# A change to a kernel

A Trainium2 kernel in raw Bass. Each change is traced through the code before it is run; then its result is given, and at the end why.

## The inputs

From the reference program:

~~~python
kernel_name = 'mk_adaln_attn_ffn_d1_seqx_r4_95f5b3'
~~~

The reference program's inputs, by name, type and shape:

~~~text
x: float32 [64, 64, 256]
condB_deltat: float32 [64]
itok_B_0_2: int32 [64]
L0_cond_amplitudes: float32 [64]
L0_cond_frequencies: float32 [64]
L0_attn_W_qkv: float32 [768, 256]
L0_attn_W_o: float32 [256, 256]
L0_attn_log_gamma: float32 [16]
L0_cond2_W1: float32 [256, 64]
L0_cond2_b1: float32 [64]
L0_cond2_v: float32 [64]
L0_ffn_clip_x: float32 [1]
L0_ffn_clip_down: float32 [1]
L0_ffn_w_gate: float32 [704, 256]
L0_ffn_w_up: float32 [704, 256]
L0_ffn_w_down: float32 [256, 704]
~~~

## The kernel

This version passes the check below. Parts that the changes do not touch are left out, as marked.

~~~python
from contextlib import ExitStack
import numpy as np
import concourse.bass as bass
from concourse import mybir
ALU = mybir.AluOpType
ACT = mybir.ActivationFunctionType
AX = mybir.AxisListType
F32 = mybir.dt.float32
F32R = mybir.dt.float32r
BF16 = mybir.dt.bfloat16
I32 = mybir.dt.int32
I8 = mybir.dt.int8
P = 128
B, S, D = 64, 64, 256
NH, DK = 16, 16
NA = 64
NI = 704
TOK = B * S
DC = D // P
HC = NH // DC
QR = HC // 2
HW = D // 2
PP = 4
TG = PP * P
G = TOK // TG
NPAIR = TOK // P
IC = -(-NI // P)
LAST = IC - 1
IH = NI - LAST * P
TB = 1024
NB = TOK // TB
U = 2 * LAST + 1
V = LAST + 1
LENT, LENT_LAST = (3, 5), (3,)
DVE_FIRST = (1, 4)
QMAX = 127.0
LN_EPS = 1e-5
NEG = 1e30
TWO_PI = 2.0 * np.pi
# ... lines 40 to 42 left out
ROUND = 1.5 * 2.0**23
RSQRT_SEED = float(0x5F3759DF)
NEWTON = 3
def build(nc, x, x_t, deltat, kinds, amp, freq, w_qkv_t, w_o_t, log_gamma, w1, b1, v, clip_x, clip_down, w_gate, w_up, w_down, out):
# ... lines 47 to 49 left out
    cs_dram = nc.dram_tensor("cs_dram", [2, TOK], F32).ap()
    x1_dram = nc.dram_tensor("x1_dram", [D, TOK], F32).ap()
    x1_u = x1_dram.rearrange("(c p) (n t) -> n p c t", p=P, t=512)
    with ExitStack() as ctx:
        def sb(name, shape, dt=F32):
            return ctx.enter_context(nc.sbuf_tensor(name, shape, dt))
        def sem(name):
            return ctx.enter_context(nc.semaphore(name))
        psum = ctx.enter_context(nc.psum_tensor("psum", [P, 8 * 512], F32))
        bank = [psum[:, 512 * i:512 * i + 512] for i in range(8)]
        arena = sb("arena", [P, NB * U * 512])
        at = [0]
        def carve(n):
            at[0] += n
            return arena[:, at[0] - n:at[0]]
# ... lines 65 to 71 left out
        x1 = [carve(PP * D).rearrange("p (n d) -> p n d", n=PP) for _ in range(2)]
# ... lines 73 to 76 left out
        pn, pT = (carve(PP * S).rearrange("p (q j) -> p q j", q=2) for _ in range(2))
# ... lines 78 to 83 left out
        def span(v):
            return 1024 if v < LAST else 512
        def hid_step(n, v):
            return arena[:, bass.ds(512 * (U * n + 2 * v), span(v))]
# ... lines 88 to 91 left out
        def raw(rows, cols, dt=F32):
            n = rows * cols * (1 if dt == I8 else 4) // 4
            at_raw[0] += n
            return pooled[:, at_raw[0] - n:at_raw[0]].bitcast(dt).rearrange("p (r d) -> p r d", r=rows)
# ... lines 96 to 119 left out
        gT = [sb(f"guT{i}", [P, DC, NI], BF16) for i in range(2)]
        gT5 = [sb(f"guT5{i}", [P, DC, 2, P], BF16) for i in range(2)]
# ... lines 122 to 124 left out
        identb = sb("identb", [P, P], BF16)
# ... lines 126 to 155 left out
        gu_ints = [early_ints[:, i * IC * D:(i + 1) * IC * D].rearrange("p (r d) -> p r d", r=IC) for i in range(2)]
# ... lines 157 to 173 left out
        xl_ok, yl_ok, wl_ok = sem("xl_ok"), sem("yl_ok"), sem("wl_ok")
# ... lines 175 to 186 left out
        s_mm, dec_done, y_mm, yT_ok, o_mm, x1_done = (sem(n) for n in ("s_mm", "dec_done", "y_mm", "yT_ok", "o_mm", "x1_done"))
        x1T_tr, x1T0_ok, x1T1_ok, w1_mm, tanh_ok, sv_mm = (sem(n) for n in ("x1T_tr", "x1T0_ok", "x1T1_ok", "w1_mm", "tanh_ok", "sv_mm"))
        rs_ok, tables_ok = sem("rs_ok"), sem("tables_ok")
        s_sub, ex_ok, p_ok, p_tr, pT_ok, pl_mm, pl_cp, pl_ok = (sem(n) for n in ("s_sub", "ex_ok", "p_ok", "p_tr", "pT_ok", "pl_mm", "pl_cp", "pl_ok"))
        gu_int, gu_tr, gu_ok, d_int, d_tr, dT_ok = (
            sem(n) for n in ("gu_int", "gu_tr", "gu_ok", "d_int", "d_tr", "dT_ok"))
# ... lines 193 to 199 left out
        TRIG, SMALL = 16 * 3, 16 * 8
        S_BANK = [4, 5, 6, 7]
        NS = DC * QR
        Y_BANK = [[bank[4], bank[5]], [bank[6], bank[7]]]
        K_BANK, Q_BANK, V_BANK = bank[0:2], bank[2:4], bank[0:2]
        scratch = bank[0].rearrange("q (i k) -> q i k", k=PP * NH)
        def o_bank(g, h):
            return bank[(1 if g < G - 1 else 2) + h]
        def x1T_bank(c):
            return bank[2:4] if c < G - 1 else bank[0:2]
        def pT_bank(c):
            return bank[2] if c < G - 2 else bank[3]
        def w1_bank(c):
            return bank[3] if c < G - 1 else bank[2]
        def sv_bank(c):
            return bank[2] if c < G - 1 else bank[3]
        def pool_bank(c):
            return bank[0:2] if c < G - 1 else bank[4:6]
        def pool_rows(y, c):
            return y[:, :, TG * c:TG * c + TG].rearrange("q k (p b j) -> q b k p j", b=2, j=S)
        def y_psum(b, half):
            return Y_BANK[half][b][:, 0:D].rearrange("q (c n t) -> q c n t", c=DC, n=2)
        def y_part(y, b, half):
            return y[:, :, :].rearrange("q c (n b t) -> q b c n t", n=PP, b=2)[:, b, :, 2 * half:2 * half + 2, :]
        def gate_bank(v):
            return psum[:, 2048 * (v % 2):2048 * (v % 2) + span(v)]
        def up_bank(v):
            return psum[:, 2048 * (v % 2) + 1024:2048 * (v % 2) + 1024 + span(v)]
        def is_lent(v, last):
            return v in (LENT_LAST if last else LENT)
        def own(n, v, last):
            return (V - len(LENT)) * n + sum(not is_lent(w, last) for w in range(v)) + 1
        def lent(n, v, last):
            return len(LENT) * n + sum(is_lent(w, last) for w in range(v)) + 1
        def made(engine, n, v, last):
            if is_lent(v, last):
                engine.wait_ge(hl_ok, lent(n, v, last))
            else:
                engine.wait_ge(h_ok, own(n, v, last))
        def before(n, v, last):
            return (n, v - 2, last) if v >= 2 else (n - 1, v + V - 2, False)
        @block.sync
        def _(sp):
# ... lines 243 to 251 left out
            for i, w in enumerate((w_gate, w_up)):
                sp.dma_start(raw_gu[i][:, 0:LAST, :], w[0:LAST * P, :].rearrange("(i p) d -> p i d", p=P)).then_inc(ld_gu[i], 16)
                for b in range(2):
                    sp.dma_start(raw_gu[i][IH * b:IH * b + IH, LAST, :], w[LAST * P:NI, :]).then_inc(ld_gu[i], 16)
            sp.dma_start(raw_d, w_down.rearrange("(c p) i -> p c i", p=P)).then_inc(ld_d, 16)
            sp.dma_start(clip[:, 0:1], clip_x.partition_broadcast(P)).then_inc(ld_small, 16)
# ... lines 258 to 263 left out
            sp.dma_start(xres[:, :, :], x_g[0]).then_inc(xres_in, 16)
            def rows(g):
                sp.wait_ge(rot_done, g)
                sp.dma_start(xinT, xt_g[g]).then_inc(xin_in, 16)
            def cosines(g):
                for k in range(2):
                    sp.dma_start(cs_rows[:, k, :], cs_dram[k, bass.ds(TG * g, TG)].partition_broadcast(P)).then_inc(cs_in, 16)
            def residuals(g):
                sp.wait_ge(x1_done, 2 * g)
                sp.dma_start(xres[:, :, :], x_g[g]).then_inc(xres_in, 16)
            def store_x1(c):
                sp.wait_ge(x1T0_ok, c + 1)
                sp.wait_ge(x1T1_ok, c + 1)
                sp.dma_start(x1_u[c], x1T[:, :, :]).then_inc(x1_out, 16)
# ... lines 278 to 308 left out
            def link(ins):
                count[0] += 1
                ins.then_inc(pool_c, 1)
                pool.wait_ge(pool_c, count[0])
# ... lines 313 to 350 left out
            def low_x(g):
                for k in range(DC):
                    pool.wait_ge(xT_ok, DC * g + k + 1)
                    pool.tensor_tensor(xT_lo[:, k, :], xrotT[:, k, :], xT[:, k, :].bitcast(F32), ALU.subtract).then_inc(xl_ok, 1)
            def allowed(c):
                def by_kind(k):
                    return kind[:, k, PP * c:PP * c + PP].unsqueeze(2).to_broadcast([P, PP, S])
                def cols(k):
                    return base[:, k, :].unsqueeze(1).to_broadcast([P, PP, S])
# ... lines 360 to 398 left out
            def multiply(n, last):
                for v in range(V):
                    if is_lent(v, last):
                        pool.wait_ge(up_ok, lent(n, v, last))
                        pool.tensor_tensor(hid_step(n, v), up[:, 0:span(v)], silu_2[:, v % 2, 0:span(v)], ALU.mult).then_inc(hl_ok, 1)
# ... lines 404 to 407 left out
        def _(act):
# ... lines 409 to 420 left out
            def link(ins):
                count[0] += 1
                ins.then_inc(act_c, 1)
                act.wait_ge(act_c, count[0])
            def integers(raw, ints_8, ints, inv, signal):
                for r in range(raw.shape[1]):
                    ins = act.activation(ints_8[:, r, :], raw[:, r, :], ACT.Identity, scale=inv[:, r:r + 1])
                link(ins)
                act.activation(ints, ints_8, ACT.Copy).then_inc(signal, 1)
            def up_weights(c):
                act.wait_ge(gu_tr, DC + c + 1)
                o = bank[6 + c][:, :].bitcast(BF16)
                act.activation(gT[1][:, c, :], o[:, 0:NI], ACT.Copy).then_inc(gu_ok, 1)
                for b in range(2):
                    act.activation(gT5[1][:, c, b, IH * b:IH * b + IH], o[:, LAST * P:NI], ACT.Copy).then_inc(gu_ok, 1)
            def down_weights(part):
                if part == 0:
                    act.wait_ge(d_tr, 1)
                    act.activation(dT[:, 0:4, :], bank[0][:, :].bitcast(BF16), ACT.Copy).then_inc(dT_ok, 1)
                    return
                last_rows = bank[1][:, :].bitcast(BF16)
                act.activation(dT[:, 4, :], last_rows[:, 0:D], ACT.Copy).then_inc(dT_ok, 1)
                for b in range(2):
                    half = slice(IH * b, IH * b + IH)
                    act.activation(dT[half, LAST + b, :], last_rows[half, D:2 * D], ACT.Copy).then_inc(dT_ok, 1)
            def k_copies(g, k):
                act.wait_ge(k_mm, DC * g + k + 1)
                act.activation(ksq[:, k, :], K_BANK[k][:, :], ACT.Square).then_inc(ksq_ok, 1)
                act.activation(kT[:, k, :], K_BANK[k][:, :], ACT.Copy).then_inc(kT_ok, 1)
            def q_copies(g, c):
                act.wait_ge(q_mm, DC * g + c + 1)
                for odd in range(2):
                    act.activation(qblk[:, c, odd, :], Q_BANK[c][:, :], ACT.Identity, scale=pmask[:, odd:odd + 1]).then_inc(q_ok, 1)
            def y_copy(g, half):
                act.wait_ge(y_mm, 2 * g + half + 1)
                for b in range(2):
                    act.activation(y_part(yT, b, half), y_psum(b, half), ACT.Copy).then_inc(yT_ok, 1)
            def next_x(g):
                act.wait_ge(rot_done, g + 1)
                act.wait_ge(v_mm, 2 * g)
                for k in range(DC):
                    act.activation(xT[:, k, :], xrotT[:, k, :], ACT.Copy).then_inc(xT_ok, 1)
            def x1_columns(c, k):
                act.wait_ge(x1T_tr, DC * c + k + 1)
                act.wait_ge(x1_out, 16 * c)
                act.activation(x1T[:, k, :], x1T_bank(c)[k][:, :], ACT.Copy).then_inc((x1T0_ok, x1T1_ok)[k], 1)
            def weights_t(c):
                act.wait_ge(p_tr, c + 1)
                act.activation(pT[:, :, :].rearrange("p q j -> p (q j)"), pT_bank(c)[:, 0:PP * S], ACT.Copy).then_inc(pT_ok, 1)
            def hidden_tanh(c):
                act.wait_ge(w1_mm, c + 1)
                act.activation(tanhT, w1_bank(c)[:, 0:TG // 2], ACT.Tanh, bias=b1_col[:, 0:1]).then_inc(tanh_ok, 1)
            def exponents(c):
                act.wait_ge(s_sub, c + 1)
                act.activation(ex[:, :, :], sm[:, :, :], ACT.Exp).then_inc(ex_ok, 1)
            def pooled_rows(c):
                act.wait_ge(pl_mm, c + 1)
                for b in range(2):
                    if c == G - 1:
                        act.wait_ge(pl_ok, G - 1 + b + 1)
                    act.activation(pool_rows(pooledT, c)[:, b], pool_bank(c)[b].rearrange("q (k p j) -> q k p j", k=DC, j=S),
                                   ACT.Copy).then_inc(pl_cp, 1)
            act.wait_ge(consts, 1)
            act.wait_ge(pmask_ok, 1)
            for k in range(DC):
                act.wait_ge(xT_tr, k + 1)
# ... lines 487 to 496 left out
            for g in range(G):
# ... lines 498 to 521 left out
                if g + 1 < G:
                    k_copies(g + 1, 1)
                    q_copies(g + 1, 0)
                y_copy(g, 1)
                if g == G - 1:
                    weights_t(c)
                    pooled_rows(c)
                if g + 1 < G:
                    q_copies(g + 1, 1)
                if g == 0:
                    act.wait_ge(d_sc_ok, 1)
                    integers(raw_d, d_8, d_ints[:, :, :], d_amax[:, 1, :], d_int)
                if g == 1:
                    act.wait_ge(g_sc_ok[0], 1)
                    integers(raw_gu[0], gu_8[0], gu_ints[0], g_inv[:, 0, :], gu_int)
            x1_columns(G - 1, 0)
            up_weights(0)
            hidden_tanh(G - 1)
            up_weights(1)
            exponents(G - 1)
            down_weights(0)
            weights_t(G - 1)
            down_weights(1)
            act.activation(table[:, :], f_col[:, :], ACT.Silu)
            pooled_rows(G - 1)
            def round_rows(i, k):
                act.activation(q8[:, k, :].rearrange("p (c t) -> p c t", c=DC), pooledT[:, :, bass.ds(512 * i, 512)],
                               ACT.Identity, scale=x_sc[:, 4:5]).then_inc(q8_ok, 1)
            def widen_rows(i, k):
                act.wait_ge(q8_ok, i)
                act.activation(xq[:, :, bass.ds(512 * i, 512)], q8[:, k, :].rearrange("p (c t) -> p c t", c=DC),
                               ACT.Copy).then_inc(xq_ok, 1)
            act.wait_ge(xs_ok, 1)
            round_rows(1, 1)
            widen_rows(1, 1)
            def gates(n, first, last):
                for v in range(V):
                    act.wait_ge(g_mm, V * n + v + 1)
# ... lines 560 to 592 left out
        def _(pe):
            pe.wait_ge(consts, 1)
            def parts(o, n, hi, lo, w_hi, w_lo, low_ready, signal, stationary_w):
                def mm(w, x, k, start=False, stop=False):
                    return pe.matmul(o, w(k), x(k), start=start, stop=stop) if stationary_w else pe.matmul(o, x(k), w(k), start=start, stop=stop)
                for k in range(n):
                    mm(w_hi, hi, k, start=(k == 0))
                    mm(w_lo, hi, k)
                low_ready()
                for k in range(n):
                    last = mm(w_hi, lo, k, stop=(k == n - 1))
                if signal is not None:
                    last.then_inc(signal, 1)
            def scores(g, c):
# ... lines 607 to 609 left out
                for p in range(PP):
                    for b in range(2):
                        t = p * P + b * S
                        for r in range(QR):
# ... lines 614 to 618 left out
                            if p == PP - 1 and b == 1:
                                mm.then_inc(s_mm, 1)
            def values(g, half, i, c):
                if i == 0 and c == 0:
                    pe.wait_ge(v_ok, PP * g + 2 * half + 2)
                    pe.wait_ge(dec_done, NS * g + NS)
                p = 2 * half + i
                at_y = (c * 2 + i) * S
                for odd in range(2):
                    for b in range(2):
                        rows = slice(S * b, S * b + S)
                        for r in range(QR):
                            at_v = (c * QR + r) * 64 + odd * 32
                            last = pe.matmul(Y_BANK[half][b][32 * r:32 * r + 32, at_y:at_y + S], vpad[rows, p, at_v:at_v + 32],
                                             dec[rows, c, r, p, odd * S:odd * S + S], start=(odd == 0), stop=(odd == 1))
                if i == 1 and c == DC - 1:
                    last.then_inc(y_mm, 1)
            def project(g, p):
                pe.wait_ge(yT_ok, 4 * g + 2 * (p // 2) + 2)
                if p == 0 and g < G - 1:
                    pe.wait_ge(kT_ok, DC * (g + 1) + DC)
                elif p == 0:
                    pe.wait_ge(s_sub, g)
                if p == 2 and g < G - 1:
                    pe.wait_ge(q_ok, 2 * DC * (g + 1) + 2)
                tokens = slice(p * P, p * P + P)
                parts(o_bank(g, p // 2)[:, (p % 2) * D:(p % 2) * D + D], DC, lambda c: yT[:, c, tokens], lambda c: yT_lo[:, c, tokens],
                      lambda c: woT[:, c, :], lambda c: woT_lo[:, c, :], lambda: pe.wait_ge(yl_ok, 4 * g + 2 * (p // 2) + 2), o_mm if p % 2 else None, False)
            def pool_tokens(c):
                pe.wait_ge(pT_ok, c + 1)
                for k in range(DC):
                    for p in range(PP):
                        for b in range(2):
                            rows = slice(S * b, S * b + S)
                            at_p = k * TG // 2 + p * S
                            last = pe.matmul(pool_bank(c)[b][:, at_p:at_p + S], x1[c % 2][rows, p, k * P:k * P + P],
                                             pT[rows, p // 2, (p % 2) * S:(p % 2) * S + S], start=True, stop=True)
                last.then_inc(pl_mm, 1)
            def x1_rows(c):
                pe.wait_ge(x1_done, 2 * c + 2)
                if c == G - 1:
                    pe.wait_ge(pl_cp, 2 * (G - 1))
                for k in range(DC):
                    for p in range(PP):
                        last = pe.transpose(x1T_bank(c)[k][:, p * P:p * P + P], x1[c % 2][:, p, k * P:k * P + P], ident[:, :])
                    last.then_inc(x1T_tr, 1)
            def weights_turn(c):
                pe.wait_ge(p_ok, c + 1)
                if c < G - 2:
                    pe.wait_ge(x1T0_ok, c + 2)
                for q in range(2):
                    last = pe.transpose(pT_bank(c)[:, q * P:q * P + P], pn[:, q, :], ident[:, :])
                last.then_inc(p_tr, 1)
            def hidden_layer(c):
                pe.wait_ge(ld_small, SMALL)
                pe.wait_ge(x1T0_ok, c + 1)
                pe.wait_ge(x1T1_ok, c + 1)
                for k in range(DC):
                    for h in range(2):
                        last = pe.matmul(w1_bank(c)[NA * h:NA * h + NA, 0:TG // 2], w1_sb[:, k, :], x1T[:, k, TG // 2 * h:TG // 2 * (h + 1)],
                                         start=(k == 0), stop=(k == DC - 1))
                last.then_inc(w1_mm, 1)
            def score_rows(c):
                pe.wait_ge(v_rep_ok, 2)
                pe.wait_ge(tanh_ok, c + 1)
                for q in range(2):
                    for e in range(2):
                        last = pe.matmul(sv_bank(c)[S * e:S * e + S, q * P:q * P + P], v_rep[:, q, :],
                                         tanhT[:, e * P:e * P + P], start=True, stop=True)
                last.then_inc(sv_mm, 1)
            def keep_clock(times, o, w, rows):
                for _ in range(times):
                    pe.matmul(o, w[:, :], rows, start=True, stop=True)
            def gate_up_weights():
                pe.wait_ge(yl_ok, 4 * G)
                for i in range(2):
                    pe.wait_ge(gu_int, 2)
                    for c in range(DC):
                        o = bank[4 + 2 * i + c][:, :].bitcast(BF16)
                        for k in range(IC):
                            n = P if k < LAST else IH
                            last = pe.transpose(o[:, k * P:k * P + n], gu_ints[i][0:n, k, c * P:c * P + P], identb[0:n, 0:n])
                        last.then_inc(gu_tr, 1)
            def down_weights():
                pe.wait_ge(d_int, 1)
                for k in range(IC):
                    n = P if k < LAST else IH
                    o = bank[0 if k < 4 else 1][:, :].bitcast(BF16)
                    for c in range(DC):
                        a = (k % 4) * D + c * P
                        last = pe.transpose(o[0:n, a:a + P], d_ints[:, c, k * P:k * P + n], identb[:, :])
                        if k == LAST:
                            last = pe.transpose(o[IH:2 * IH, a:a + P], d_ints[:, c, k * P:k * P + n], identb[:, :])
                last.then_inc(d_tr, 1)
            def project_x(g, o, s, j, signal):
                cols = slice(j * P, j * P + P)
                parts(o[j][:, :], DC, lambda k: xT[:, k, :], lambda k: xT_lo[:, k, :], lambda k: wT[:, s, k, cols],
                      lambda k: wT_lo[:, s, k, cols], lambda: pe.wait_ge(xl_ok, DC * g + DC), signal, True)
            def project_half(g, o, s, j, step, signal):
                cols = slice(j * P, j * P + P)
                if step == 0:
                    pe.matmul(o[j][:, :], wT[:, s, 0, cols], xT[:, 0, :], start=True, stop=False)
                    pe.matmul(o[j][:, :], wT_lo[:, s, 0, cols], xT[:, 0, :], start=False, stop=False)
                    pe.matmul(o[j][:, :], wT[:, s, 1, cols], xT[:, 1, :], start=False, stop=False)
                else:
                    pe.matmul(o[j][:, :], wT_lo[:, s, 1, cols], xT[:, 1, :], start=False, stop=False)
                    pe.wait_ge(xl_ok, DC * g + DC)
                    pe.matmul(o[j][:, :], wT[:, s, 0, cols], xT_lo[:, 0, :], start=False, stop=False)
                    pe.matmul(o[j][:, :], wT[:, s, 1, cols], xT_lo[:, 1, :], start=False, stop=True).then_inc(signal, 1)
            def squares(g, k, half=None):
                if half != 1:
                    pe.wait_ge(ksq_ok, DC * g + k + 1)
                    if k == 0:
                        pe.wait_ge(kT_ok, DC * g + 1)
                for p in range(PP) if half is None else range(2 * half, 2 * half + 2):
                    last = pe.matmul(scratch[:, 0, p * NH + k * HC:p * NH + k * HC + HC], ksq[:, k, p * P:p * P + P], hmask[:, :],
                                     start=True, stop=True)
                if k == DC - 1 and half != 0:
                    last.then_inc(var_mm, 1)
            def project_v(g):
                pe.wait_ge(rs_ok, g + 1)
                if g:
                    pe.wait_ge(x1_done, 2 * g - 1)
                for j in range(2):
                    for p in range(2 * j, 2 * j + 2):
                        tokens = slice(p * P, p * P + P)
                        parts(V_BANK[j][:, (p % 2) * D:(p % 2) * D + D], DC, lambda k: xT[:, k, tokens], lambda k: xT_lo[:, k, tokens],
                              lambda k: wT[:, 2, k, :], lambda k: wT_lo[:, 2, k, :], lambda: None,
                              v_mm if p % 2 else None, False)
# ... lines 748 to 765 left out
            for g in range(G):
# ... lines 767 to 783 left out
                if g + 1 < G:
                    values(g, 0, 0, 0)
                    pe.wait_ge(xT_ok, DC * (g + 1) + DC)
                    if g >= 2:
                        pe.wait_ge(pl_cp, 2 * c - 1)
                    project_half(g + 1, K_BANK, 1, 0, 0, k_mm)
                    values(g, 0, 0, 1)
                    project_half(g + 1, K_BANK, 1, 0, 1, k_mm)
                    values(g, 0, 1, 0)
                    if g >= 2:
                        pe.wait_ge(pl_cp, 2 * c)
                    project_half(g + 1, K_BANK, 1, 1, 0, k_mm)
                    values(g, 0, 1, 1)
                    project_half(g + 1, K_BANK, 1, 1, 1, k_mm)
                    values(g, 1, 0, 0)
                    if g:
                        pe.wait_ge(s_sub, g)
                    else:
                        pe.wait_ge(csT_ok, 1)
                    project_half(g + 1, Q_BANK, 0, 0, 0, q_mm)
                    values(g, 1, 0, 1)
                    project_half(g + 1, Q_BANK, 0, 0, 1, q_mm)
                    values(g, 1, 1, 0)
                    project_half(g + 1, Q_BANK, 0, 1, 0, q_mm)
                    values(g, 1, 1, 1)
                    squares(g + 1, 0, 0)
                    project_half(g + 1, Q_BANK, 0, 1, 1, q_mm)
                    squares(g + 1, 0, 1)
                    project(g, 0)
                    squares(g + 1, 1, 0)
                    project(g, 1)
                    squares(g + 1, 1, 1)
                    project(g, 2)
                    project(g, 3)
                else:
                    for half in range(2):
                        for i in range(2):
                            for k in range(DC):
                                values(g, half, i, k)
                    weights_turn(c)
                    pe.wait_ge(pl_cp, 2 * c)
                    pool_tokens(c)
                    for p in range(PP):
                        project(g, p)
            gate_up_weights()
            x1_rows(G - 1)
            hidden_layer(G - 1)
            down_weights()
            score_rows(G - 1)
            keep_clock(8, bank[2], identb, gu_ints[0][:, 0:2, :])
            weights_turn(G - 1)
            keep_clock(3, bank[2], identb, gu_ints[0][:, 0:2, :])
            pe.wait_ge(gu_ok, 12)
            pool_tokens(G - 1)
            def every_row(col, ready, done):
                pe.wait_ge(ready, 1)
                pe.transpose(bank[6][:, 0:P], col.to_broadcast([P, P]), ident[:, :]).then_inc(done, 1)
            pe.wait_ge(gu_ok, 12)
            keep_clock(3, bank[7], identb, gT[0][:, 0, 0:512])
            every_row(x_sc[:, 0:1], xm_ok, xm_all)
            keep_clock(10, bank[7], identb, gT[0][:, 0, 0:512])
            def products(n, first, last):
                for v in range(V):
                    for i, done in ((0, g_mm), (1, u_mm)):
                        o = gate_bank(v) if i == 0 else up_bank(v)
                        if first and v == 0 and i == 0:
                            pe.wait_ge(pl_cp, 2 * G)
                            pe.wait_ge(gu_ok, 12)
                            pe.wait_ge(xq0_ok, 1)
                        elif v == 0 and i == 0:
                            pe.wait_ge(xq_ok, 2 * n + 1)
                        if not (first and v < 2):
                            m, w, in_last = before(n, v, last)
                            if i == 0:
                                pe.wait_ge(silu_ok, V * m + w + 1)
                            elif is_lent(w, in_last):
                                pe.wait_ge(up_ok, lent(m, w, in_last))
                            else:
                                pe.wait_ge(h_ok, own(m, w, in_last))
                        if v < LAST:
                            for half in range(2):
                                if first and v == 0 and i == 0 and half == 1:
                                    pe.wait_ge(xq_ok, 1)
                                for c in range(DC):
                                    mm = pe.matmul(o[:, 512 * half:512 * half + 512], gT[i][:, c, v * P:v * P + P],
                                                   xq[:, c, bass.ds(TB * n + 512 * half, 512)], start=(c == 0), stop=(c == DC - 1))
                        else:
                            for m in range(2 * DC):
                                c, b = m // 2, m % 2
                                mm = pe.matmul(o[:, :], gT5[i][:, c, b, :], xq[:, c, bass.ds(TB * n + 512 * b, 512)],
                                               start=(m == 0), stop=(m == 2 * DC - 1))
                        mm.then_inc(done, 1)
            products(0, True, False)
            with pe.Fori(1, NB - 1) as n:
                products(n, False, False)
            products(NB - 1, False, True)
            def down(n):
                for v in range(V):
                    pe.wait_ge(hq_ok, V * n + v + 1)
                    for half in range(2):
                        u, w = (2 * v + half, v) if v < LAST else (U - 1, LAST + half)
                        for c in range(DC):
                            if v == 0 and n >= 2:
                                pe.wait_ge(fin_ok, 4 * (n - 2) + 2 * half + c + 1)
                            mm = pe.matmul(bank[4 * (n % 2) + 2 * half + c][:, :], dT[:, w, c * P:c * P + P], hid_q[:, U * n + u, 0:512],
                                           start=(v == 0), stop=(v == LAST))
                            if v == LAST:
                                mm.then_inc(d_mm, 1)
            pe.wait_ge(h_ok, own(NB - 1, V - 1, True))
            pe.wait_ge(up_ok, lent(NB - 1, LENT_LAST[-1], True))
            pe.wait_ge(silu_ok, V * NB)
            pe.wait_ge(dT_ok, 4)
            every_row(h_sc[:, 0:1], hm_ok, hm_all)
            for n in range(NB):
                down(n)
        @block.vector
        def _(dve):
            count = [0]
            def link(ins):
                count[0] += 1
                ins.then_inc(dve_c, 1)
                dve.wait_ge(dve_c, count[0])
            dve.memset(v_rep[:, :, :], 0.0).then_inc(dve_c, 1)
            for i in range(2):
                dve.memset(gT5[i][:, :, :, :], 0.0).then_inc(dve_c, 1)
            dve.memset(dT[:, LAST:IC + 1, :], 0.0).then_inc(dve_c, 1)
            count[0] += 4
            dve.wait_ge(ld_lg, 16)
# ... lines 912 to 947 left out
            dve.tensor_tensor(xrot[:, :, 0:HW], rot[:, 0, :, :], rot[:, 1, :, :], ALU.subtract).then_inc(rot_left, 1)
            dve.tensor_tensor(x1[0][:, :, HW:D], right, cos, ALU.mult).then_inc(dve_c, 1)
            count[0] += 2
            dve.wait_ge(dve_c, count[0])
            dve.tensor_tensor(xrot[:, :, HW:D], x1[0][:, :, 0:HW], x1[0][:, :, HW:D], ALU.add).then_inc(rot_done, 1)
            def low_weights(i, w, hi, lo):
                dve.wait_ge(w_ok, i + 1)
                dve.tensor_tensor(lo, w, hi.bitcast(F32), ALU.subtract).then_inc(wl_ok, 1)
# ... lines 956 to 964 left out
                dve.wait_ge(xT_ok, k + 1)
                dve.tensor_tensor(xT_lo[:, k, :], bank[k][:, :], xT[:, k, :].bitcast(F32), ALU.subtract).then_inc(xl_ok, 1)
            link(dve.tensor_tensor(heads, raw_heads, mean[:, :, :].unsqueeze(3).to_broadcast([P, DC, NH, DK]), ALU.subtract))
            dve.tensor_copy(wT[:, 1, :, :], centred).then_inc(wk_ok, 1)
            dve.wait_ge(wk_ok, 1)
            dve.tensor_tensor(wT_lo[:, 1, :, :], centred, wT[:, 1, :, :].bitcast(F32), ALU.subtract).then_inc(wk_ok, 1)
            def gate_weights():
                for c in range(DC):
                    dve.wait_ge(gu_tr, c + 1)
                    o = bank[4 + c][:, :].bitcast(BF16)
                    dve.tensor_copy(gT[0][:, c, :], o[:, 0:NI]).then_inc(gu_ok, 1)
                    for b in range(2):
                        dve.tensor_copy(gT5[0][:, c, b, IH * b:IH * b + IH], o[:, LAST * P:NI]).then_inc(gu_ok, 1)
            low_weights(1, raw_qkv[:, :, 2 * D:3 * D], wT[:, 2, :, :], wT_lo[:, 2, :, :])
            low_weights(2, raw_o, woT[:, :, :], woT_lo[:, :, :])
            def scales(raw, amax, inv, signal):
                link(dve.tensor_reduce(amax, raw, AX.X, ALU.max, apply_absolute_value=True))
                link(dve.tensor_scalar(amax, amax, 1.0 / QMAX, None, ALU.mult))
                dve.reciprocal(inv, amax).then_inc(signal, 1)
            def gu_scales(i):
                dve.wait_ge(ld_gu[i], 16 * 3)
                scales(raw_gu[i], g_sc[:, i, :], g_inv[:, i, :], g_sc_ok[i])
            def down_scales():
                dve.wait_ge(ld_d, 16)
                scales(raw_d, d_amax[:, 0, :], d_amax[:, 1, :], d_sc_ok)
            gu_scales(1)
            def decays(g, c):
                for r in range(QR):
                    dve.wait_ge(s_mm, NS * g + QR * c + r + 1)
                    h = c * HC + 2 * r
                    two_heads = decay[:, h:h + 2, :].rearrange("p h t -> p (h t)").unsqueeze(1).to_broadcast([P, PP, P])
                    dve.tensor_tensor(dec[:, c, r, :, :], bank[S_BANK[r]].rearrange("q (n k) -> q n k", n=PP), two_heads,
                                      ALU.mult).then_inc(dec_done, 1)
            def residual(g, h):
                dve.wait_ge(o_mm, 2 * g + h + 1)
                if h == 0:
                    dve.wait_ge(xres_in, 16 * g + 16)
                two = slice(2 * h, 2 * h + 2)
                dve.tensor_tensor(x1[g % 2][:, two, :], o_bank(g, h).rearrange("q (p d) -> q p d", p=2), xres[:, two, :],
                                  ALU.add).then_inc(x1_done, 1)
            def low_y(g, half):
                for b in range(2):
                    dve.wait_ge(yT_ok, 4 * g + 2 * half + b + 1)
                    dve.tensor_tensor(y_part(yT_lo, b, half), y_psum(b, half), y_part(yT, b, half).bitcast(F32), ALU.subtract).then_inc(yl_ok, 1)
            def kind_flags():
                dve.wait_ge(ld_small, SMALL)
# ... lines 1011 to 1024 left out
            def pooling_setup():
                for h in range(2):
                    rows = slice(NA * h, NA * h + NA)
                    dve.tensor_scalar(v_rep[rows, h, :], ones[rows, 0:S], v_col[rows, 0:1], None, ALU.mult).then_inc(v_rep_ok, 1)
                dve.tensor_copy(identb[:, :], ident[:, :]).then_inc(dve_c, 1)
                count[0] += 1
            N_LINKS = 2 + 3 * NEWTON
            C_LINKS = 5
            def newton(g):
                done = [0]
                def step(ins):
                    done[0] += 1
                    ins.then_inc(attn_c, 1)
                    dve.wait_ge(attn_c, N_LINKS * g + done[0])
                dve.wait_ge(var_mm, g + 1)
                sums, ve, t, seed = (scratch[:, i, :] for i in range(4))
                y = rs[:, :]
                step(dve.tensor_scalar(ve, sums, 1.0 / DK, LN_EPS, ALU.mult, ALU.add))
                step(dve.tensor_scalar(seed.bitcast(I32), ve.bitcast(I32), 1, None, ALU.logical_shift_right))
                step(dve.tensor_scalar(y.bitcast(I32), seed.bitcast(I32), -1.0, RSQRT_SEED, ALU.mult, ALU.add))
                for n in range(NEWTON):
                    step(dve.tensor_tensor(t, ve, y, ALU.mult))
                    step(dve.scalar_tensor_tensor(t, t, -0.5, y, ALU.mult, ALU.mult))
                    last = dve.scalar_tensor_tensor(y, t, 1.5, y, ALU.add, ALU.mult)
                    if n < NEWTON - 1:
                        step(last)
                last.then_inc(rs_ok, 1)
                assert done[0] == N_LINKS
            def scale_v(g, p):
                dve.wait_ge(rs_ok, g + 1)
                dve.wait_ge(v_mm, 2 * g + p // 2 + 1)
                rows = V_BANK[p // 2][:, (p % 2) * D:(p % 2) * D + D].rearrange("q (n o d) -> q n o d", o=2, d=DK)
                slots = vpad[:, p, :].rearrange("q (n s d) -> q n s d", s=4, d=DK)[:, :, 0:4:3, :]
                norm = rs[:, p * NH:p * NH + NH].rearrange("q (n o) -> q n o", o=2).unsqueeze(3).to_broadcast([P, NH // 2, 2, DK])
                dve.tensor_tensor(slots, rows, norm, ALU.mult).then_inc(v_ok, 1)
            def cstep(c, i, ins):
                ins.then_inc(cond_c, 1)
                dve.wait_ge(cond_c, C_LINKS * c + i)
            def softmax_scores(c):
                dve.wait_ge(sv_mm, c + 1)
                dve.wait_ge(masks_on, c + 1)
                cstep(c, 1, dve.tensor_tensor(sm[:, :, :], sv_bank(c)[:, 0:PP * S].rearrange("p (n l) -> p n l", l=S), mask, ALU.add))
                cstep(c, 2, dve.tensor_reduce(sm_c[:, 0, :], sm[:, :, :], AX.X, ALU.max))
                dve.tensor_tensor(sm[:, :, :], sm[:, :, :], sm_c[:, 0, :].unsqueeze(2).to_broadcast([P, PP, S]),
                                  ALU.subtract).then_inc(s_sub, 1)
            def softmax_weights(c):
                dve.wait_ge(ex_ok, c + 1)
                cstep(c, 3, dve.tensor_reduce(sm_c[:, 1, :], ex[:, :, :], AX.X, ALU.add))
                cstep(c, 4, dve.tensor_tensor(sm_c[:, 2, :], sm_c[:, 1, :], cnt[:, PP * c:PP * c + PP], ALU.mult))
                cstep(c, 5, dve.reciprocal(sm_c[:, 3, :], sm_c[:, 2, :]))
                if c:
                    dve.wait_ge(p_tr, c)
                dve.tensor_tensor(pn[:, :, :].rearrange("p q (b l) -> p (q b) l", l=S), ex[:, :, :],
                                  sm_c[:, 3, :].unsqueeze(2).to_broadcast([P, PP, S]), ALU.mult).then_inc(p_ok, 1)
            def largest_rows(c):
                dve.wait_ge(pl_cp, 2 * c + 2)
                dve.tensor_reduce(p_max[:, c:c + 1], pooledT[:, :, TG * c:TG * c + TG], AX.XY, ALU.max,
                                  apply_absolute_value=True).then_inc(pl_ok, 1)
            newton(0)
            for g in range(G):
# ... lines 1085 to 1106 left out
                    gu_scales(0)
                    dve.wait_ge(lg_exp, 2)
                    link(dve.tensor_scalar(clip_s[:, 1, :], clip_s[:, 0, :], 1.0, QMAX, ALU.add, ALU.mult))
                    link(dve.reciprocal(clip_s[:, 2, :], clip_s[:, 1, :]))
                if g + 1 < G:
                    newton(g + 1)
                else:
                    largest_rows(c)
                residual(g, 0)
                residual(g, 1)
            c = G - 1
            dve.wait_ge(x1T_tr, DC * c + DC)
            dve.wait_ge(x1_out, 16 * c)
            dve.tensor_copy(x1T[:, 1, :], x1T_bank(c)[1][:, :]).then_inc(x1T1_ok, 1)
            gate_weights()
            softmax_scores(c)
            softmax_weights(c)
            dve.wait_ge(pl_mm, G)
            for b in range(2):
                dve.tensor_reduce(p_max[:, c + b:c + b + 1], pool_bank(c)[b][:, :], AX.X, ALU.max,
                                  apply_absolute_value=True).then_inc(pl_ok, 1)
            dve.wait_ge(pl_ok, G + 1)
            dve.tensor_reduce(x_sc[:, 0:1], p_max[:, 0:G + 1], AX.X, ALU.max).then_inc(xm_ok, 1)
            dve.wait_ge(xm_all, 1)
            link(dve.tensor_reduce(x_sc[:, 1:2], bank[6][:, 0:P], AX.X, ALU.max))
            link(dve.tensor_tensor(x_sc[:, 3:4], x_sc[:, 1:2], clip_s[:, 2, 0:1], ALU.mult))
# ... lines 1133 to 1138 left out
            def largest(n, v, last):
                made(dve, n, v, last)
                dve.tensor_reduce(h_max[:, bass.ds(n, 1), v:v + 1], hid_step(n, v), AX.X, ALU.max,
                                  apply_absolute_value=True).then_inc(hm_done, 1)
            def hidden(n, last):
                for v in range(V):
                    if not is_lent(v, last):
                        dve.wait_ge(silu_ok, V * n + v + 1)
                        dve.wait_ge(u_mm, V * n + v + 1)
                        dve.tensor_tensor(hid_step(n, v), up_bank(v), silu_2[:, v % 2, 0:span(v)], ALU.mult).then_inc(h_ok, 1)
                    for w in (v - 2, v - 1):
                        if w >= 0 and w == v - (2 if is_lent(w, last) else 1):
                            largest(n, w, last)
                largest(n, V - 1, last)
# ... lines 1153 to 1164 left out
            def squeeze(v):
                dve.tensor_scalar(h8_flat[:, 1024 * v:1024 * v + span(v)], hid_step(0, v), k_col[:, v:v + 1], None, ALU.mult).then_inc(h80_ok, 1)
            def widen(n, v):
                m = span(v) // 512
                if n == 0 and v in DVE_FIRST:
                    dve.wait_ge(h80_ok, DVE_FIRST.index(v) + 1)
                else:
                    dve.wait_ge(h8_ok, V * n + v + 1 - sum(w < v or n > 0 for w in DVE_FIRST))
                dve.tensor_copy(hid_q[:, U * n + 2 * v:U * n + 2 * v + m, 0:512], h8[:, 2 * v:2 * v + m, :]).then_inc(hq_ok, 1)
            def finish(n, i):
                half, c = i // DC, i % DC
                tile = pooledT[:, c, 1024 * n + 512 * half:1024 * n + 512 * half + 512]
                dve.wait_ge(d_mm, 4 * n + i + 1)
                dve.wait_ge(x1_in_ok[2 * n + half], 16)
                dve.scalar_tensor_tensor(tile, bank[4 * (n % 2) + i][:, :], d_col[:, c:c + 1], tile, ALU.mult, ALU.add).then_inc(fin_ok, 1)
# ... lines 1180 to 1194 left out
_INS = {"x": "x", "x_t": "x", "deltat": "condB_deltat", "kinds": "itok_B_0_2", "amp": "L0_cond_amplitudes", "freq": "L0_cond_frequencies",
# ... lines 1196 to 1198 left out
def kernel(**inputs):
# ... lines 1200 to 1205 left out
    for arg, name in _INS.items():
# ... lines 1207 to 1209 left out
        args[arg] = nc.dram_tensor(f"in_{arg}", a.shape, _mybir.dt.from_np(a.dtype), kind="ExternalInput").ap()
    args["out"] = nc.dram_tensor("out_0", (D, TOK), F32, kind="ExternalOutput").ap()
# ... lines 1212 to 1215 left out
~~~

## The check

Each version is built for the chip and then run in the instruction-level simulator with its race detector on. The run must end, and the outputs must be finite and agree with the reference within bounds. A version can fail by a data race, a semaphore race, a deadlock, NaN or inf, wrong values, a read of memory that it has not written, or a refusal by the build. The simulator fills memory that was never written with NaN and refuses most reads of bytes that still belong to an earlier tile.

## Change 1, to the kernel above

~~~diff
--- before.py
+++ after.py
@@ -206,7 +206,7 @@
         def o_bank(g, h):
             return bank[(1 if g < G - 1 else 2) + h]
         def x1T_bank(c):
-            return bank[2:4] if c < G - 1 else bank[0:2]
+            return bank[2:4] if c < G - 1 else bank[4:6]
         def pT_bank(c):
             return bank[2] if c < G - 2 else bank[3]
         def w1_bank(c):
@@ -214,7 +214,7 @@
         def sv_bank(c):
             return bank[2] if c < G - 1 else bank[3]
         def pool_bank(c):
-            return bank[0:2] if c < G - 1 else bank[4:6]
+            return bank[0:2]
         def pool_rows(y, c):
             return y[:, :, TG * c:TG * c + TG].rearrange("q k (p b j) -> q b k p j", b=2, j=S)
         def y_psum(b, half):
@@ -428,7 +428,7 @@
                 link(ins)
                 act.activation(ints, ints_8, ACT.Copy).then_inc(signal, 1)
             def up_weights(c):
-                act.wait_ge(gu_tr, DC + c + 1)
+                act.wait_ge(gu_tr, c + 1)
                 o = bank[6 + c][:, :].bitcast(BF16)
                 act.activation(gT[1][:, c, :], o[:, 0:NI], ACT.Copy).then_inc(gu_ok, 1)
                 for b in range(2):
@@ -477,6 +477,7 @@
                 act.wait_ge(pl_mm, c + 1)
                 for b in range(2):
                     if c == G - 1:
+                        act.wait_ge(pl_mm, G + b)
                         act.wait_ge(pl_ok, G - 1 + b + 1)
                     act.activation(pool_rows(pooledT, c)[:, b], pool_bank(c)[b].rearrange("q (k p j) -> q k p j", k=DC, j=S),
                                    ACT.Copy).then_inc(pl_cp, 1)
@@ -525,7 +526,8 @@
                 y_copy(g, 1)
                 if g == G - 1:
                     weights_t(c)
-                    pooled_rows(c)
+                    down_weights(0)
+                    down_weights(1)
                 if g + 1 < G:
                     q_copies(g + 1, 1)
                 if g == 0:
@@ -539,9 +541,8 @@
             hidden_tanh(G - 1)
             up_weights(1)
             exponents(G - 1)
-            down_weights(0)
+            pooled_rows(G - 2)
             weights_t(G - 1)
-            down_weights(1)
             act.activation(table[:, :], f_col[:, :], ACT.Silu)
             pooled_rows(G - 1)
             def round_rows(i, k):
@@ -646,18 +647,25 @@
                       lambda c: woT[:, c, :], lambda c: woT_lo[:, c, :], lambda: pe.wait_ge(yl_ok, 4 * g + 2 * (p // 2) + 2), o_mm if p % 2 else None, False)
             def pool_tokens(c):
                 pe.wait_ge(pT_ok, c + 1)
-                for k in range(DC):
-                    for p in range(PP):
-                        for b in range(2):
-                            rows = slice(S * b, S * b + S)
-                            at_p = k * TG // 2 + p * S
-                            last = pe.matmul(pool_bank(c)[b][:, at_p:at_p + S], x1[c % 2][rows, p, k * P:k * P + P],
-                                             pT[rows, p // 2, (p % 2) * S:(p % 2) * S + S], start=True, stop=True)
-                last.then_inc(pl_mm, 1)
+                def mm(k, p, b):
+                    rows = slice(S * b, S * b + S)
+                    at_p = k * TG // 2 + p * S
+                    return pe.matmul(pool_bank(c)[b][:, at_p:at_p + S], x1[c % 2][rows, p, k * P:k * P + P],
+                                     pT[rows, p // 2, (p % 2) * S:(p % 2) * S + S], start=True, stop=True)
+                if c < G - 1:
+                    for k in range(DC):
+                        for p in range(PP):
+                            for b in range(2):
+                                last = mm(k, p, b)
+                    last.then_inc(pl_mm, 1)
+                    return
+                for b in range(2):
+                    for k in range(DC):
+                        for p in range(PP):
+                            last = mm(k, p, b)
+                    last.then_inc(pl_mm, 1)
             def x1_rows(c):
                 pe.wait_ge(x1_done, 2 * c + 2)
-                if c == G - 1:
-                    pe.wait_ge(pl_cp, 2 * (G - 1))
                 for k in range(DC):
                     for p in range(PP):
                         last = pe.transpose(x1T_bank(c)[k][:, p * P:p * P + P], x1[c % 2][:, p, k * P:k * P + P], ident[:, :])
@@ -689,19 +697,14 @@
             def keep_clock(times, o, w, rows):
                 for _ in range(times):
                     pe.matmul(o, w[:, :], rows, start=True, stop=True)
-            def gate_up_weights():
-                pe.wait_ge(yl_ok, 4 * G)
-                for i in range(2):
-                    pe.wait_ge(gu_int, 2)
-                    for c in range(DC):
-                        o = bank[4 + 2 * i + c][:, :].bitcast(BF16)
-                        for k in range(IC):
-                            n = P if k < LAST else IH
-                            last = pe.transpose(o[:, k * P:k * P + n], gu_ints[i][0:n, k, c * P:c * P + P], identb[0:n, 0:n])
-                        last.then_inc(gu_tr, 1)
-            def down_weights():
-                pe.wait_ge(d_int, 1)
+            def gate_up_weights(i, c):
+                o = bank[4 + 2 * i + c][:, :].bitcast(BF16)
                 for k in range(IC):
+                    n = P if k < LAST else IH
+                    last = pe.transpose(o[:, k * P:k * P + n], gu_ints[i][0:n, k, c * P:c * P + P], identb[0:n, 0:n])
+                last.then_inc(gu_tr, 1)
+            def down_weights(first):
+                for k in range(first, first + 2):
                     n = P if k < LAST else IH
                     o = bank[0 if k < 4 else 1][:, :].bitcast(BF16)
                     for c in range(DC):
@@ -709,7 +712,8 @@
                         last = pe.transpose(o[0:n, a:a + P], d_ints[:, c, k * P:k * P + n], identb[:, :])
                         if k == LAST:
                             last = pe.transpose(o[IH:2 * IH, a:a + P], d_ints[:, c, k * P:k * P + n], identb[:, :])
-                last.then_inc(d_tr, 1)
+                if first + 2 == IC:
+                    last.then_inc(d_tr, 1)
             def project_x(g, o, s, j, signal):
                 cols = slice(j * P, j * P + P)
                 parts(o[j][:, :], DC, lambda k: xT[:, k, :], lambda k: xT_lo[:, k, :], lambda k: wT[:, s, k, cols],
@@ -801,47 +805,54 @@
                     else:
                         pe.wait_ge(csT_ok, 1)
                     project_half(g + 1, Q_BANK, 0, 0, 0, q_mm)
+                    squares(g + 1, 0, 0)
                     values(g, 1, 0, 1)
                     project_half(g + 1, Q_BANK, 0, 0, 1, q_mm)
+                    squares(g + 1, 0, 1)
                     values(g, 1, 1, 0)
                     project_half(g + 1, Q_BANK, 0, 1, 0, q_mm)
+                    squares(g + 1, 1, 0)
                     values(g, 1, 1, 1)
-                    squares(g + 1, 0, 0)
                     project_half(g + 1, Q_BANK, 0, 1, 1, q_mm)
-                    squares(g + 1, 0, 1)
-                    project(g, 0)
-                    squares(g + 1, 1, 0)
-                    project(g, 1)
                     squares(g + 1, 1, 1)
-                    project(g, 2)
-                    project(g, 3)
+                    for p in range(PP):
+                        project(g, p)
                 else:
                     for half in range(2):
                         for i in range(2):
                             for k in range(DC):
                                 values(g, half, i, k)
+                            if half == 0 and i == 0:
+                                pe.wait_ge(d_int, 1)
+                                pe.wait_ge(pl_cp, 2 * c)
+                            if half == 0 or i == 0:
+                                down_weights(2 * (2 * half + i))
                     weights_turn(c)
-                    pe.wait_ge(pl_cp, 2 * c)
-                    pool_tokens(c)
                     for p in range(PP):
                         project(g, p)
-            gate_up_weights()
+            pe.wait_ge(yl_ok, 4 * G)
+            pe.wait_ge(gu_int, 2)
+            for c in range(DC):
+                gate_up_weights(1, c)
             x1_rows(G - 1)
+            keep_clock(3, bank[7], identb, gu_ints[0][:, 0:2, :])
             hidden_layer(G - 1)
-            down_weights()
+            gate_up_weights(0, 0)
             score_rows(G - 1)
-            keep_clock(8, bank[2], identb, gu_ints[0][:, 0:2, :])
+            gate_up_weights(0, 1)
+            pe.wait_ge(dT_ok, 4)
+            pool_tokens(G - 2)
             weights_turn(G - 1)
             keep_clock(3, bank[2], identb, gu_ints[0][:, 0:2, :])
-            pe.wait_ge(gu_ok, 12)
+            pe.wait_ge(pl_cp, 2 * (G - 1))
             pool_tokens(G - 1)
             def every_row(col, ready, done):
                 pe.wait_ge(ready, 1)
                 pe.transpose(bank[6][:, 0:P], col.to_broadcast([P, P]), ident[:, :]).then_inc(done, 1)
             pe.wait_ge(gu_ok, 12)
-            keep_clock(3, bank[7], identb, gT[0][:, 0, 0:512])
+            keep_clock(5, bank[7], identb, gT[0][:, 0, 0:512])
             every_row(x_sc[:, 0:1], xm_ok, xm_all)
-            keep_clock(10, bank[7], identb, gT[0][:, 0, 0:512])
+            keep_clock(6, bank[7], identb, gT[0][:, 0, 0:512])
             def products(n, first, last):
                 for v in range(V):
                     for i, done in ((0, g_mm), (1, u_mm)):
@@ -968,13 +979,12 @@
             dve.tensor_copy(wT[:, 1, :, :], centred).then_inc(wk_ok, 1)
             dve.wait_ge(wk_ok, 1)
             dve.tensor_tensor(wT_lo[:, 1, :, :], centred, wT[:, 1, :, :].bitcast(F32), ALU.subtract).then_inc(wk_ok, 1)
-            def gate_weights():
-                for c in range(DC):
-                    dve.wait_ge(gu_tr, c + 1)
-                    o = bank[4 + c][:, :].bitcast(BF16)
-                    dve.tensor_copy(gT[0][:, c, :], o[:, 0:NI]).then_inc(gu_ok, 1)
-                    for b in range(2):
-                        dve.tensor_copy(gT5[0][:, c, b, IH * b:IH * b + IH], o[:, LAST * P:NI]).then_inc(gu_ok, 1)
+            def gate_weights(c):
+                dve.wait_ge(gu_tr, DC + c + 1)
+                o = bank[4 + c][:, :].bitcast(BF16)
+                dve.tensor_copy(gT[0][:, c, :], o[:, 0:NI]).then_inc(gu_ok, 1)
+                for b in range(2):
+                    dve.tensor_copy(gT5[0][:, c, b, IH * b:IH * b + IH], o[:, LAST * P:NI]).then_inc(gu_ok, 1)
             low_weights(1, raw_qkv[:, :, 2 * D:3 * D], wT[:, 2, :, :], wT_lo[:, 2, :, :])
             low_weights(2, raw_o, woT[:, :, :], woT_lo[:, :, :])
             def scales(raw, amax, inv, signal):
@@ -1110,19 +1120,19 @@
                     link(dve.reciprocal(clip_s[:, 2, :], clip_s[:, 1, :]))
                 if g + 1 < G:
                     newton(g + 1)
-                else:
-                    largest_rows(c)
                 residual(g, 0)
                 residual(g, 1)
             c = G - 1
             dve.wait_ge(x1T_tr, DC * c + DC)
             dve.wait_ge(x1_out, 16 * c)
             dve.tensor_copy(x1T[:, 1, :], x1T_bank(c)[1][:, :]).then_inc(x1T1_ok, 1)
-            gate_weights()
+            gate_weights(0)
             softmax_scores(c)
+            gate_weights(1)
             softmax_weights(c)
-            dve.wait_ge(pl_mm, G)
+            largest_rows(c - 1)
             for b in range(2):
+                dve.wait_ge(pl_mm, G + b)
                 dve.tensor_reduce(p_max[:, c + b:c + b + 1], pool_bank(c)[b][:, :], AX.X, ALU.max,
                                   apply_absolute_value=True).then_inc(pl_ok, 1)
             dve.wait_ge(pl_ok, G + 1)
~~~

### Trace

1. The hunks, in order.
 - `x1T_bank(G-1)` moves from banks 0-1 to banks 4-5. `pool_bank` is always banks 0-1.
 - ACT `up_weights` waits `gu_tr` at c+1. `pooled_rows(G-1)` adds a `pl_mm` wait of G+b.
 - ACT at g=G-1: `pooled_rows(c)` after `weights_t(c)` becomes `down_weights(0)` and `(1)`. In the tail, `pooled_rows(G-2)` goes between `exponents` and `weights_t(G-1)`.
 - PE `pool_tokens(G-1)` goes bank by bank with two `pl_mm` increments. `x1_rows` loses its `pl_cp` wait.
 - PE `gate_up_weights(i, c)` and `down_weights(first)` are split up.
 - PE main loop: `squares` moves earlier. At g=G-1, `down_weights` sits among `values`, and `pool_tokens(c)` leaves, with its waits on `pl_cp` and, inside, `pT_ok`.
 - PE tail: new order, `pool_tokens(G-2)` added, and a new `keep_clock(3, bank[7], ...)`.
 - DVE: `gate_weights(c)` is split, `largest_rows(c - 1)` moves to the tail, and there are `pl_mm` waits per bank.

2. Constants: TOK=4096, TG=512, G=8, IC=6, LAST=5, IH=64, NS=8. The line that sets c in the loops is left out. `softmax_scores(c)` after `c = G - 1`, with the tail's `G - 2`, fits c=g-1, so c=6 at g=7.

3. `pl_mm` counts: c=0..6 give 7, then b=0 gives 8 and b=1 gives 9. ACT waits 8 and 9, and so does DVE. `pl_ok`: `largest_rows` 0..6 give 7, then 8 and 9. `pooled_rows(7)` waits `G - 1 + b + 1`, which is 8 and 9. `dve.wait_ge(pl_ok, G + 1)` is 9. The counts agree.

4. Can `squares(g + 1, 0, 0)` overwrite K data in bank 0 too soon? It waits `ksq_ok` and `kT_ok` for k=0, so ACT has read bank 0. `squares(g + 1, 1, 0)` waits for the k=1 square. ACT issues `k_copies(g + 1, 1)` before `q_copies(g + 1, 0)` and `y_copy(g, 1)`, so no printed line there needs later PE work. The ACT lines before it are left out. `newton(g+1)` uses bank 0, while `project` writes banks 1 and 2.

5. `down_weights` at g=7. The first call, on bank 0 (k=0,1), follows `values(7, 0, 0, *)`, whose wait is `v_ok` ≥ 4·7+2=30. `scale_v` for p=0,1 has therefore read bank 0. `pl_cp` ≥ 12 covers the pooled rows 0..5. The third call (k=4,5) goes to bank 1 after `values(7, 1, 0, *)`, which waits `v_ok` ≥ 32. `d_tr` rises once, when first+2=6. ACT then makes 1+1+2=4 `dT_ok` increments, and `pool_tokens(G-2)` waits for 4 before writing banks 0-1. This is closed.

6. Bank 3 at g=7. `pT_bank(6)` takes `bank[2] if c < G - 2 else bank[3]`, so it is bank 3. `weights_turn(6)` writes columns 0:256 of bank 3 and raises `p_tr` to 7. ACT `weights_t(6)` reads `pT_bank(c)[:, 0:PP * S]`, the same 256 columns, and raises `pT_ok` to 7.
 `o_bank(7, 1)` is `bank[2 + 1]`, also bank 3. `project(7, 2)` writes columns 0:256 of it with `start=True`. What stops this write until ACT has read?

7. Before the change, `pool_tokens(c)` lay between them with `pe.wait_ge(pT_ok, c + 1)`, so the read came first. That call is gone from this place. The PE stream is now `weights_turn(6)`, then `project(7, 0..3)`. The waits left are:
 - p=0: `yT_ok` ≥ 30, `s_sub` ≥ 7, and `yl_ok` ≥ 30 inside.
 - p=1: the same `yT_ok` and `yl_ok` values.
 - p=2: `yT_ok` ≥ 4·7+2+2=32. The `q_ok` wait applies only for `g < G - 1`. `yl_ok` ≥ 32 comes after four matmuls have been issued.
 
 Could `yT_ok` ≥ 32 imply the read? ACT runs `y_copy(g, 1)`, which brings `yT_ok` to 32, and only then `weights_t(c)`. So `yT_ok` at 32 says nothing about `weights_t(6)`. `yl_ok` comes from DVE, and no printed DVE line waits on `pT_ok`. `s_sub` ≥ 7 is softmax work, earlier than `p_ok`.
 
 Nothing therefore orders the ACT read of bank 3 against the PE write to the same bytes. The timing is tight as well: the end of `y_copy(7, 1)` releases both `weights_t(6)` and `project(7, 2)`. The Trainium skill's PSUM page says that two engines on one bank and quadrant at once raise a collision error and that the hardware does not arbitrate.

8. Tail, banks 4-7. `gate_up_weights(1, c)` writes `bank[4 + 2 * i + c]`, so banks 6 and 7, after `yl_ok` ≥ 32 has freed the Y banks. `x1_rows(7)` fills banks 4-5. Then `keep_clock(3, bank[7], identb, gu_ints[0][:, 0:2, :])` writes all 512 columns of bank 7.
 ACT reads bank 7 in `up_weights(1)`, which follows `hidden_tanh(7)`. That call waits `w1_mm` ≥ 8, which `hidden_layer(7)` raises after `keep_clock`. So the read is ordered, but always finds integers of w_gate as fp32 where the transposed bf16 chunk should be. `gT[1][:, 1, :]` is finite and wrong. This is a second fault, of values, without a race of its own.

9. The rest of the tail. `gate_up_weights(0, 0)` writes bank 4 after `hidden_layer`'s `x1T0_ok` and `x1T1_ok` waits of 8, so x1T has been read out. `gate_weights` waits `gu_tr` at 3 and 4, and PE makes increments 3 and 4 with nothing circular.
 `pT` is rewritten by `weights_t(7)` after ACT's `pooled_rows(6)`, which waits `pl_mm` ≥ 7, so `pool_tokens(6)` has read it. `pool_tokens(7)` waits `pl_cp` ≥ 14. `products` waits `pl_cp` ≥ 16 and `gu_ok` ≥ 12. No deadlock shows.

10. Forecast. There are two faults. The bank 3 pair at g=7 is unordered on every schedule, overlaps in bytes, and is met inside the main loop, before the tail. The bank 7 overwrite is certain but appears only when the outputs are compared. The expected first failure is a data race between ACT's `weights_t(6)` and PE's `project(7, 2)` on bank 3.

Verdict before the run: it fails with a data race (chance of passing: 3 in 100).

### Result

The version failed with a data race.

~~~text
PsumBankConflict: PSUM bank conflict (core 0): PE WRITE(psum) and the earlier Activation READ(psum) both use PSUM bank 3, partitions 0-31, and nothing orders them: the earlier instruction is Activation instruction #186 and engine PE is only synchronized with Activation instructions through #185.
Prior Instruction I-768 : ACT Activation wait:S[p_tr]>=7 out=[dt.float32@arena_set+16128:[[22528, 128], [1, 256]]] in=[dt.float32@psum_set+1536:[[4096, 128], [1, 256]], 0, 1, 0] func=ActivationFunctionType.Copy  update:S[pT_ok]++1
Current Instruction I-3749 :  PE Matmult wait:S[yT_ok]>=32 out=[dt.float32@psum_set+1536:[[4096, 128], [1, 256]]] in=[dt.float32r@woT_set:[[512, 128], [1, 256]], dt.float32r@yT_set+256:[[1024, 128], [1, 128]]] start_tensor_calc=True stop_tensor_calc=False tile_size=(128, 128) tile_position=(0, 0) 
~~~

## Trying a fix

Steps 6 and 7 found it: I-768 is `weights_t(6)`, waiting `p_tr` at 7, and I-3749 is `project(7, 2)`, waiting `yT_ok` at 32. The write needs `pT_ok` at 7. Step 8's bank 7 overwrite needs a free bank: bank 2, after `x1_done` at 16.

~~~diff
--- before.py
+++ after.py
@@ -643,4 +643,6 @@
                 if p == 2 and g < G - 1:
                     pe.wait_ge(q_ok, 2 * DC * (g + 1) + 2)
+                elif p == 2:
+                    pe.wait_ge(pT_ok, g)
                 tokens = slice(p * P, p * P + P)
                 parts(o_bank(g, p // 2)[:, (p % 2) * D:(p % 2) * D + D], DC, lambda c: yT[:, c, tokens], lambda c: yT_lo[:, c, tokens],
@@ -836,5 +838,5 @@
                 gate_up_weights(1, c)
             x1_rows(G - 1)
-            keep_clock(3, bank[7], identb, gu_ints[0][:, 0:2, :])
+            keep_clock(3, bank[2], identb, gu_ints[0][:, 0:2, :])
             hidden_layer(G - 1)
             gate_up_weights(0, 0)
~~~

`pT_ok` reaches 7 when `weights_t(6)` has read bank 3, and its only PE need, `weights_turn(6)`, is issued earlier, so no cycle arises. In the tail bank 2 has been read by `residual(7, 0)`, and `hidden_layer` then starts afresh there. Bank 7 keeps its transposed weights. The remaining risk is the reordered tail, never yet run, and storage such as `dT` whose allocation is left out. Chance of passing: 88 in 100.

The patched version passed the check.

The run confirms that the two edits together pass the check; neither was run alone, and the patched version was not run on a chip. The wait cures the race and gives up only the overlap of `project(7, 2)` with `weights_t(6)`. The forecast's "its only PE need, `weights_turn(6)`" is too narrow: ACT first runs `y_copy(7, 1)`, which waits `y_mm` at 16 from `values`, also issued earlier on PE.

## Why change 1 failed

The deciding rule is that two engines on one PSUM bank and quadrant need an order between them. It comes from the message, and the Trainium skill's PSUM page agrees. In the passing kernel the `pe.wait_ge(pT_ok, c + 1)` inside `pool_tokens(c)`, ahead of `project`, gave it.

The hardware does not arbitrate: an overlap raises a collision error and can give wrong reads. A late read would also find projection sums in place of weights. So a chip is exposed too, depending on timing (not run).

The trace in hindsight. Steps 6 and 7 decide the case and hold. The result bears out step 2's reading that c=6 at g=7, where the line setting c is left out: the message prints `S[p_tr]>=7`.

Step 8's second fault holds on the printed order, but no run showed it: the race stopped the first run, and the patched version writes `bank[2]` in that `keep_clock` call. Step 4 leaves open the ACT lines before `k_copies(g + 1, 1)`, which are left out; the patched version ran to its end, so they cause no deadlock.

To carry over. When a PE call is moved out of a stream, list the semaphore waits inside it, and for each later access to a PSUM bank find which remaining wait covers the last access of that bank by another engine. A count raised just before that access on the same engine does not cover it.
